# A change to a kernel

A Trainium2 kernel in Tile. Each change is traced through the code before it is run; then its result is given, and at the end why.

## The reference

~~~python
import numpy as np
import jax
import jax.numpy as jnp
def _softmax(x, axis=-1):
    return jax.nn.softmax(x, axis=axis)
def _gelu(x):
    return jax.nn.gelu(x, approximate=True)
def _silu(x):
    return jax.nn.silu(x)
def _sigmoid(x):
    return jax.nn.sigmoid(x)
def _layernorm(x, axis=-1, eps=1e-05):
    m = jnp.mean(x, axis=axis, keepdims=True)
    v = jnp.var(x, axis=axis, keepdims=True)
    return (x - m) / jnp.sqrt(v + eps)
def _scatter_add(tgt, idx, src, axis=0):
    return tgt.at[idx].add(src)
def _segment_sum(src, seg, n):
    return jax.ops.segment_sum(src, seg, n)
kernel_name = 'mk_gnn_preln_d2_gnn_r8_4cfd62'
def setup_inputs(seed: int=0):
    np.random.seed(seed)
    _w = jnp.asarray
    def _rec_inputs():
        import jax
        import jax.numpy as jnp
        _gk = jax.random.key(seed)
        x = -0.0003713 + 1 * jax.random.normal(jax.random.fold_in(_gk, 1), (6250, 128), jnp.float32)
        src = jax.random.randint(jax.random.fold_in(_gk, 2), (200000,), 0, 6250, jnp.int32)
        dst = jnp.minimum((6250 * jax.random.uniform(jax.random.fold_in(_gk, 3), (200000,)) ** 2.0).astype(jnp.int32), 49999)
        _o = jnp.argsort(dst, stable=True)
        src = src[_o]
        dst = dst[_o]
        edge_attr_64 = 0.000102155 + 1.00015 * jax.random.normal(jax.random.fold_in(_gk, 11), (200000, 64), jnp.float32)
        edge_weight = jax.random.uniform(jax.random.fold_in(_gk, 13), (200000,), jnp.float32, 0.0, 0.999999)
        return (x, src, dst, edge_attr_64, edge_weight)
    x, src, dst, edge_attr_64, edge_weight = _rec_inputs()
    def _L0_gnn_setup():
        import jax, jax.numpy as jnp
        import numpy as np
        N_NODES = 12500
        N_EDGES = 62500
        IN_CH = 128
        EDGE_CH = 64
        def _glorot(key, shape):
            fan_in, fan_out = (shape[0], shape[1])
            lim = (6.0 / (fan_in + fan_out)) ** 0.5
            return jax.random.uniform(key, shape, jnp.float32, -lim, lim)
        key = jax.random.key(seed)
        ks = jax.random.split(key, 14)
        x = jax.random.normal(ks[0], (N_NODES, IN_CH), jnp.float32)
        edge_index = jax.random.randint(ks[1], (2, N_EDGES), 0, N_NODES, jnp.int64)
        edge_attr = jax.random.normal(ks[2], (N_EDGES, EDGE_CH), jnp.float32)
        timestamps = jax.random.uniform(ks[3], (N_EDGES,), jnp.float32)
        We1 = _glorot(ks[4], (EDGE_CH, 2 * EDGE_CH))
        be1 = jnp.zeros((2 * EDGE_CH,), jnp.float32)
        We2 = _glorot(ks[5], (2 * EDGE_CH, IN_CH))
        be2 = jnp.zeros((IN_CH,), jnp.float32)
        Wt = _glorot(ks[6], (1, IN_CH))
        bt = jnp.zeros((IN_CH,), jnp.float32)
        Wn1 = _glorot(ks[7], (2 * IN_CH, IN_CH))
        bn1 = jnp.zeros((IN_CH,), jnp.float32)
        Wn2 = _glorot(ks[8], (IN_CH, IN_CH))
        bn2 = jnp.zeros((IN_CH,), jnp.float32)
        return {'x': x, 'edge_index': edge_index, 'edge_attr': edge_attr, 'timestamps': timestamps, 'We1': We1, 'be1': be1, 'We2': We2, 'be2': be2, 'Wt': Wt, 'bt': bt, 'Wn1': Wn1, 'bn1': bn1, 'Wn2': Wn2, 'bn2': bn2}
    _L0_gnn_all = _L0_gnn_setup()
    _L0_gnn_in = {k: v for k, v in _L0_gnn_all.items() if k in ('We1', 'be1', 'We2', 'be2', 'Wt', 'bt', 'Wn1', 'bn1', 'Wn2', 'bn2')}
    del _L0_gnn_all
    def _L1_gnn_setup():
        import jax, jax.numpy as jnp
        import numpy as np
        N_NODES = 6250
        key = jax.random.key(seed)
        ks = jax.random.split(key, 5)
        d_in, d_out = (128, 128)
        x = jax.random.normal(ks[0], (N_NODES, d_in), dtype=jnp.float32)
        edge_index = jax.random.randint(ks[1], (2, 100000), 0, N_NODES, dtype=jnp.int64)
        W1 = jax.random.normal(ks[2], (d_in, d_out), dtype=jnp.float32) * (1.0 / np.sqrt(d_in))
        b1 = jnp.zeros((d_out,), dtype=jnp.float32)
        W2 = jax.random.normal(ks[3], (d_out, d_out), dtype=jnp.float32) * (1.0 / np.sqrt(d_out))
        b2 = jnp.zeros((d_out,), dtype=jnp.float32)
        return {'x': x, 'edge_index': edge_index, 'W1': W1, 'b1': b1, 'W2': W2, 'b2': b2}
    _L1_gnn_all = _L1_gnn_setup()
    _L1_gnn_in = {k: v for k, v in _L1_gnn_all.items() if k in ('W1', 'b1', 'W2', 'b2')}
    del _L1_gnn_all
    return {'x': x, 'src': src, 'dst': dst, 'edge_attr_64': edge_attr_64, 'edge_weight': edge_weight, 'L0_gnn_We1': _L0_gnn_in['We1'], 'L0_gnn_be1': _L0_gnn_in['be1'], 'L0_gnn_We2': _L0_gnn_in['We2'], 'L0_gnn_be2': _L0_gnn_in['be2'], 'L0_gnn_Wt': _L0_gnn_in['Wt'], 'L0_gnn_bt': _L0_gnn_in['bt'], 'L0_gnn_Wn1': _L0_gnn_in['Wn1'], 'L0_gnn_bn1': _L0_gnn_in['bn1'], 'L0_gnn_Wn2': _L0_gnn_in['Wn2'], 'L0_gnn_bn2': _L0_gnn_in['bn2'], 'L1_gnn_W1': _L1_gnn_in['W1'], 'L1_gnn_b1': _L1_gnn_in['b1'], 'L1_gnn_W2': _L1_gnn_in['W2'], 'L1_gnn_b2': _L1_gnn_in['b2']}
def reference(x, src, dst, edge_attr_64, edge_weight, L0_gnn_We1, L0_gnn_be1, L0_gnn_We2, L0_gnn_be2, L0_gnn_Wt, L0_gnn_bt, L0_gnn_Wn1, L0_gnn_bn1, L0_gnn_Wn2, L0_gnn_bn2, L1_gnn_W1, L1_gnn_b1, L1_gnn_W2, L1_gnn_b2):
    import jax
    import jax.numpy as jnp
    def _L0_gnn_ref(x, edge_index, edge_attr, timestamps, We1, be1, We2, be2, Wt, bt, Wn1, bn1, Wn2, bn2):
        import jax, jax.numpy as jnp
        import numpy as np
        N_NODES = 12500
        N_EDGES = 62500
        IN_CH = 128
        EDGE_CH = 64
        def _glorot(key, shape):
            fan_in, fan_out = (shape[0], shape[1])
            lim = (6.0 / (fan_in + fan_out)) ** 0.5
            return jax.random.uniform(key, shape, jnp.float32, -lim, lim)
        ts = timestamps[:, None]
        ef = jax.nn.relu(edge_attr @ We1 + be1) @ We2 + be2
        tw = jax.nn.sigmoid(ts @ Wt + bt)
        ef = ef * tw
        row, col = (edge_index[0], edge_index[1])
        combined = jnp.concatenate([x[row], ef], axis=1)
        msg = jax.nn.relu(combined @ Wn1 + bn1) @ Wn2 + bn2
        out = jax.ops.segment_sum(msg, col, num_segments=x.shape[0])
        return out + x
    def _L1_gnn_ref(x, edge_index, W1, b1, W2, b2):
        import jax, jax.numpy as jnp
        import numpy as np
        N_NODES = 6250
        src, dst = (edge_index[0], edge_index[1])
        agg = jax.ops.segment_sum(x[src], dst, num_segments=x.shape[0])
        h = x + agg
        h = jax.nn.relu(h @ W1 + b1)
        h = h @ W2 + b2
        return jax.nn.relu(h)
    edge_index = jnp.stack([src, dst])
    h = jnp.maximum(_layernorm(x, axis=-1), 0.0)
    x = x + _L0_gnn_ref(h, edge_index, edge_attr_64, edge_weight, L0_gnn_We1, L0_gnn_be1, L0_gnn_We2, L0_gnn_be2, L0_gnn_Wt, L0_gnn_bt, L0_gnn_Wn1, L0_gnn_bn1, L0_gnn_Wn2, L0_gnn_bn2)
    h = jnp.maximum(_layernorm(x, axis=-1), 0.0)
    x = x + _L1_gnn_ref(h, edge_index, L1_gnn_W1, L1_gnn_b1, L1_gnn_W2, L1_gnn_b2)
    return x
_drawn_inputs = setup_inputs
def setup_inputs(seed=0):
    import zlib
    import numpy as np
    out = dict(_drawn_inputs(seed))
    spreads = {'L0_gnn_be1': (0.0, 0.1),
     'L0_gnn_be2': (0.0, 0.1),
     'L0_gnn_bt': (0.0, 0.65),
     'L0_gnn_bn1': (0.0, 0.1),
     'L0_gnn_bn2': (0.0, 0.1),
     'L1_gnn_b1': (0.0, 2.0),
     'L1_gnn_b2': (0.0, 2.0)}
    factors = {'edge_weight': 45.774, 'L0_gnn_Wt': 7.198}
    for name, (base, spread) in spreads.items():
        noise = np.random.default_rng([zlib.crc32(name.encode()), seed]).standard_normal(out[name].shape)
        drawn = base * np.exp(spread * noise) if base else spread * noise
        out[name] = jnp.asarray(drawn.astype(out[name].dtype))
    for name, factor in factors.items():
        out[name] = (out[name] * factor).astype(out[name].dtype)
    return out
~~~

## The kernel

This version passes the check below. Parts that the changes do not touch are left out, as marked.

~~~python
import math
from contextlib import ExitStack
import concourse.bass as bass
import concourse.tile as tile
from concourse import mybir
F32 = mybir.dt.float32
F16 = mybir.dt.float16
I32 = mybir.dt.int32
U8 = mybir.dt.uint8
AF = mybir.ActivationFunctionType
OP = mybir.AluOpType
AX = mybir.AxisListType
PSUM = bass.MemoryType.PSUM
DRAM = bass.MemoryType.DRAM
P = 128
GT = 4
# ... lines 17 to 28 left out
EARLY = 300
# ... lines 30 to 37 left out
        self.lo, self.hi, self.groups, self.wmax = lo, hi, groups, wmax
        self.next_lo = None
class Plan:
    def __init__(self, n_nodes, n_edges):
# ... lines 42 to 45 left out
        self.NG = len(self.groups)
        self.wmax = max(w for _, _, w in self.groups)
        limit = int(KEEP * ET)
        early = min(EARLY, limit // 3)
        blocks, cur, used, t = [], [], 0, 0
        while True:
# ... lines 52 to 55 left out
            if used + w > SE:
# ... lines 57 to 62 left out
                cur, used = [], 0
# ... lines 64 to 70 left out
        while t < limit:
            b0, cur = t, []
# ... lines 73 to 90 left out
        self.p0 = self.pieces(self.groups, [int(c * self.NG) for c in CUTS])
# ... lines 92 to 127 left out
    def pieces(self, groups, cuts):
        cuts = sorted({0, len(groups)} | {c for c in cuts if 0 < c < len(groups)})
        out = []
        for c0, c1 in zip(cuts[:-1], cuts[1:]):
# ... lines 132 to 135 left out
            hi = int(m) + d + w
# ... lines 137 to 153 left out
        for o, ps in ((0, self.p0), (self.o_b, self.pb)):
# ... lines 155 to 173 left out
        rows = np.zeros((3, self.ET), np.int32)
# ... lines 175 to 196 left out
def build(tc, a, out, n_nodes, n_edges):
    nc = tc.nc
    pl = Plan(n_nodes, n_edges)
    NT = (n_nodes + P - 1) // P
    NTF = n_nodes // P
    NREM = n_nodes - NTF * P
    ET, NG, NA, NBG, TA = pl.ET, pl.NG, pl.NA, pl.NBG, pl.TA
# ... lines 204 to 211 left out
    NBL = len(pl.blocks)
    HB = (NT + 1) // 2
    ONE = 512 // NT
    with ExitStack() as ctx:
        consts = ctx.enter_context(tc.tile_pool(name="consts", bufs=1))
        dram = ctx.enter_context(tc.tile_pool(name="dram", bufs=1, space=DRAM))
        gtab = dram.tile([n_nodes, 3 * 64], F32, name="gtab")
        htab = dram.tile([n_nodes, 2 * P], F16, name="htab")
        x1d = dram.tile([n_nodes, P], F32, name="x1d")
# ... lines 221 to 223 left out
        XB = [0] * NBL
# ... lines 225 to 400 left out
        def stats(pool, x4, k, mv, rows=P):
# ... lines 402 to 405 left out
        def normal(h4, x4, k, rs, nm, o, rows=P):
# ... lines 407 to 409 left out
        def node_chunks(a0, a1):
            res, s = [], a0
            while s < a1:
                if s == NTF:
                    res.append((s, 1, NREM))
                    s += 1
                else:
                    k = min(4, min(a1, NTF) - s)
                    res.append((s, k, P))
                    s += k
            return res
        def rows_of(ap, s, k, rows):
            if rows == P:
                return ap[s * P:(s + k) * P, :].rearrange("(j p) c -> p j c", p=P)
            return ap[s * P:s * P + rows, :].rearrange("(j p) c -> p j c", j=1)
        def nodes_in(wp, pp, hv):
            chunks = node_chunks(0, NT)
# ... lines 427 to 434 left out
            def fetch(b):
                for s, k, rows in b:
                    x4 = wp.tile([P, 4, P], F32, name="x4", bufs=nch)
                    nc.sync.dma_start(x4[:rows, :k], rows_of(a["x"], s, k, rows))
                    xs[s] = x4
            def roots(b, mv):
                k, rows = 4 * (len(b) - 1) + b[-1][1], b[0][2]
                v, w, y, u, nm = (wp.tile([P, 8], F32, name=f"nt{i}")[:rows, :k] for i in range(5))
                for i, (s, _, _) in enumerate(b):
                    rsnm[s] = (y, nm, 4 * i)
                if batches.index(b) % 2 == 0 or b is batches[1]:
# ... lines 446 to 452 left out
                for _ in range(3):
# ... lines 454 to 459 left out
            def moments(b, mv):
# ... lines 461 to 463 left out
                todo = [(4 * i + j, xs[s][:rows, j], rows) for i, (s, k, rows) in enumerate(b) for j in range(k)]
                for i in range(len(todo) + 2):
                    if i < len(todo):
                        o, x, rows = todo[i]
                        yield nc.vector.bn_stats(st[:rows, o], x)
                    if i >= 2:
                        o, x, rows = todo[i - 2]
                        yield nc.vector.bn_aggr(mv[:rows, o], st[:rows, o])
            def norms():
                prev = iter(())
                for b in batches + [None]:
                    if b is not None:
# ... lines 476 to 480 left out
                    while live:
                        for it in list(live):
                            if next(it, it) is it:
                                live.remove(it)
                    yield 1
                    if b is not None:
                        prev = roots(b, mv)
            def apply(s, k, rows):
                rs, nm, o = rsnm[s]
                x4 = xs[s]
                for j in range(k):
                    h, r, m = hv[:rows, s + j], rs[:rows, o + j:o + j + 1], nm[:rows, o + j:o + j + 1]
                    if j == 3 and s > 4 and s % 8 == 0:
                        nc.vector.tensor_scalar(h, x4[:rows, j], r, m, op0=OP.mult, op1=OP.add)
                        nc.vector.tensor_scalar(h, h, 0.0, None, op0=OP.max)
                    else:
                        nc.scalar.activation(h, x4[:rows, j], AF.Relu, bias=m, scale=r)
# ... lines 498 to 508 left out
            def store(s, k, rows):
# ... lines 510 to 512 left out
                nc.sync.dma_start(rows_of(gtab, s, k, rows), g4[:rows, :k])
# ... lines 514 to 520 left out
            next(nit)
            next(nit)
            for c in range(nch + 3):
                if c < nch:
                    apply(*chunks[c])
                if c % 2 == 0:
                    next(nit, None)
                if 0 <= c - 1 < nch:
                    turn(*chunks[c - 1])
                    copy(*chunks[c - 1])
                if 0 <= c - 2 < nch:
                    prod(*chunks[c - 2])
                    store(*chunks[c - 2])
                yield 1
        def gather(dst, tab, idx):
            nc.gpsimd.indirect_dma_start(
                out=dst, out_offset=None, in_=tab,
                in_offset=bass.IndirectOffsetOnAxis(ap=idx, axis=0))
        def onehot(dst, w, cols, at=0):
# ... lines 540 to 542 left out
        def newton(v, y, u, nm, mv):
            yield nc.vector.tensor_scalar(v, mv[..., 1], EPS, None, op0=OP.add)
            yield nc.vector.tensor_scalar(y.bitcast(I32), v.bitcast(I32), -0.5, float(0x5F3759DF),
                                          op0=OP.mult, op1=OP.add)
            for _ in range(3):
                yield nc.vector.scalar_tensor_tensor(u, y, -0.5, y, op0=OP.mult, op1=OP.mult)
# ... lines 549 to 554 stand in the diff
        def mid_chunk(wp, pp, get, s, k, rows, h2, tag, q, x4=None):
            hl = h2[:, s:s + k]
            if x4 is None:
                x4 = wp.tile([P, 4, P], F32, name="xm")
                nc.sync.dma_start(x4[:rows, :k], rows_of(a["x"], s, k, rows))
# ... lines 560 to 562 left out
                add_h(x4, s, k, rows, h2)
            st = wp.tile([P, 4, 6], F32, name="stm")
            mv = wp.tile([P, 4, 2], F32, name="mvm")
            for j0 in range(0, k, 2):
                j1 = min(j0 + 2, k)
                yield "p"
                pn = pp.tile([P, 2, P], F32, name="pn", tag=tag)
                for j in range(j0, j1):
                    c = (s + j) * P
# ... lines 572 to 578 stand in the diff
            for j in range(k):
                yield "v"
                nc.vector.bn_aggr(mv[:rows, j], st[:rows, j])
            y, nm = (wp.tile([P, 4], F32, name=f"nm{i}") for i in range(2))
            v, u = (wp.tile([P, 4], F32, name=f"nv{i}") for i in range(2))
            yield "v"
            for _ in newton(*(t[:rows, :k] for t in (v, y, u, nm)), mv[:rows, :k]):
                yield "v"
            h4 = wp.tile([P, 4, P], F32, name="h4b")
            for j in range(k):
                yield "a"
                nc.scalar.activation(h4[:rows, j], x4[:rows, j], AF.Relu,
                                     bias=nm[:rows, j:j + 1], scale=y[:rows, j:j + 1])
            yield "v"
# ... lines 593 to 600 stand in the diff
                nc.vector.tensor_reduce(most[:, s:s + 1], get(1, c, e - c)[0:1], AX.X, OP.max)
        def out_chunk(wp, pp, cols, s, k, rows, h2, xt=None):
            n = (k - 1) * P + rows
            if xt is None:
                x4 = wp.tile([P, 4, P], F32, name="xo")
                nc.sync.dma_start(x4[:rows, :k], rows_of(x1d, s, k, rows))
            else:
                x4 = xt[1][:, s - xt[0]:s - xt[0] + k]
            pt = pp.tile([P, 4, P], F32, name="pt3", tag="o1")
            for j in range(k):
                for i in range(2):
                    nc.tensor.matmul(pt[:, j, :rows], h2[:rows, s + j, i], identh[:rows, :rows],
# ... lines 613 to 631 left out
            nc.vector.scalar_tensor_tensor(y2[:rows, :k], y[:rows, :k], 0.0, x4[:rows, :k],
                                           op0=OP.max, op1=OP.add)
            nc.sync.dma_start(rows_of(out, s, k, rows), y2[:rows, :k])
        def regs(engine, i, k, top):
            _, vals = nc.values_load_multi_w_load_instructions(
# ... lines 637 to 640 left out
        def edges_main(h2, late):
            with ExitStack() as c2:
# ... lines 643 to 646 left out
                mp = c2.enter_context(tc.tile_pool(name="emid", bufs=2))
                pA = c2.enter_context(tc.tile_pool(name="epA", bufs=1, space=PSUM))
                pK = c2.enter_context(tc.tile_pool(name="epK", bufs=1, space=PSUM))
                c2.enter_context(tc.manual_schedule())
                ld, st, todo = {}, {}, []
                asz = max(p.hi - p.lo for p in pl.p0)
                cur = {}
                clear = []
                def ready_piece(i):
                    p = pl.p0[i]
                    k = pl.p0[i - 1].hi - p.lo if i else 0
                    t = ap.tile([P, 2, asz], F32, name="acc")
                    cur["next"] = t
                    for part in range(2):
                        for c in range(k, p.hi - p.lo, 256):
                            e = min(c + 256, p.hi - p.lo)
                            clear.append(lambda part=part, c=c, e=e: nc.vector.memset(t[:, part, c:e], 0.0))
                def open_piece(i):
                    while clear:
                        clear.pop(0)()
                    p, t = pl.p0[i], cur["next"]
                    if i:
                        q, old = pl.p0[i - 1], cur["acc"]
                        k = q.hi - p.lo
                        nc.vector.tensor_copy(t[:, :, 0:k], old[:, :, p.lo - q.lo:p.lo - q.lo + k])
                    cur.update(i=i, acc=t)
# ... lines 673 to 679 stand in the diff
                    e = lp.tile([64, LD * GT * P], F32, name="ea")
                    nc.sync.dma_start(e[:, 0:c1 - c0], a["eaT"][:, c0:c1])
                    tb = lp.tile([P, LD * GT * P], F32, name="tb")
# ... lines 683 to 697 left out
                def first(g):
# ... lines 699 to 702 left out
                    d["p1"] = pA.tile([P, GT * P], F32, name="p1", tag="p1")
# ... lines 704 to 709 left out
                def second(g):
                    d = st[g]
                    n = d["n"]
                    p = pA.tile([P, GT * P], F32, name="pb2")
# ... lines 714 to 726 left out
                LAST = int(UNTIL * NG)
                G3 = min(t for t, _, w in pl.agroups[pl.ND:] + [(TA, 0, NT)] if w > ONE) // GT
                def ring():
                    turn["at"] = (turn["at"] + 1) % (3 if FIRST * NG - 4 < cur["g"] < G3 else 4)
# ... lines 731 to 734 left out
                def blk_of(b):
# ... lines 736 to 738 left out
                    return r.rearrange("p (x w) -> p x w", x=NT)
                def one_hots(g):
                    t0, k, _ = groups[g]
# ... lines 742 to 744 left out
                    for t in range(t0, t0 + k):
                        w = tile_of[t][4]
                        n = NT * w
# ... lines 748 to 751 left out
                    if tile_of[t0 + k - 1][1] >= pl.ND - 1:
                        C = wp.tile([P, GT, NT], F16, name="C", bufs=3)
                        onehot(C[:, :k], NT, key2[:, t0:t0 + k], 1)
# ... lines 755 to 757 left out
                def count(g, j):
                    if not 0 <= g < NG or j >= groups[g][1] or groups[g][0] + j >= TA:
# ... lines 760 to 767 left out
                    xm = NT if w <= ONE else HB
                    parts = [(0, xm)] + ([(xm, NT)] if xm < NT else [])
                    if t == t0:
                        kst["ps"] = [ring() for _ in parts]
                    ps = kst["ps"]
                    last = t == t0 + n - 1
                    for c, (x0, x1) in enumerate(parts):
                        nc.tensor.matmul(ps[c][:, :(x1 - x0) * w], obs[t], R[:, x0 * w:x1 * w],
                                         start=(t == t0), stop=(last and not (dense and t == t0)))
                        if dense and t == t0:
                            nc.tensor.matmul(
                                ps[c][:, :(x1 - x0) * w].rearrange("p (x w) -> p x w", w=w)[:, :, 0],
                                obs[t - 1], hot[t - 1][1][:, x0:x1], start=False, stop=last)
# ... lines 781 to 795 left out
                    for (x0, x1), q in zip(parts, ps):
                        nc.scalar.activation(
                            blk[:, x0:x1, at], q[:, :(x1 - x0) * w].rearrange("p (x w) -> p x w", w=w), AF.Copy)
                    if kst["i"] == len(pl.blocks[b]):
                        for c in range(8):
                            stores.append((b, blk, NT * c // 8, NT * (c + 1) // 8))
                stores = []
                def store():
                    if stores:
                        b, blk, x0, x1 = stores.pop(0)
                        nc.sync.dma_start(cnt[b][:, x0 * wide[b]:x1 * wide[b]],
                                          blk[:, x0:x1].rearrange("p x w -> p (x w)"))
                def ready():
                    return min([c[2] for c in active] + [c[1] for c in todo] + [pl.p0[cur["i"]].lo // P])
                def early():
                    for b in range(pl.NE, NBL):
                        while b >= kst["b"] or any(x[0] == b for x in stores):
                            yield 0
                        xe = min(ready(), (LAST - cur["g"] - 4) // EVERY)
                        if xe < 4:
                            return
                        p = banks[3][:, 0:SW]
                        prev = None
                        for x in range(xe + 1):
                            if x < xe:
                                if x % 4 == 0:
                                    n = min(4, xe - x)
                                    u = wp.tile([P, 4, SW], U8, name="eu")
                                    nc.sync.dma_start(u[:, 0:n].rearrange("p x w -> p (x w)"),
                                                      cnt[b][:, x * SW:(x + n) * SW])
                                    if x == 0:
                                        yield 1
                                f = wp.tile([P, SW], F16, name="ef16")
                                if x % 2:
                                    nc.vector.tensor_copy(f, u[:, x % 4])
                                else:
                                    nc.scalar.activation(f, u[:, x % 4], AF.Copy)
                            if prev is not None:
                                for i in range(2):
                                    nc.tensor.matmul(p, h2[:, x - 1, i], prev, start=(x == 1 and i == 0),
                                                     stop=(x == xe and i == 1))
                            prev = f
                            yield 1
                        t = wp.tile([P, SW], F32, name="part")
                        nc.scalar.activation(t, p, AF.Copy)
                        nc.sync.dma_start(part[b], t)
                        XB[b] = xe
                def again():
                    n = MORE * SW
                    slots = []
                    for r in raws[1:]:
                        for o in range(0, NT * SW - 3 * n + 1, 3 * n):
# ... lines 848 to 850 left out
                    def ahead():
                        for b in range(pl.NE, NBL):
                            if XB[b]:
                                continue
                            if cur["last"]:
                                return
                            x1 = min(ready(), NTF)
                            for x in range(0, x1, MORE):
                                yield b, x, min(x + MORE, x1), x1
# ... lines 860 to 862 left out
                    while True:
                        while len(plan) < k + LA:
                            c = next(src, None)
                            if c is None:
                                break
                            plan.append(c)
                            b, x0, x1, _ = c
                            t, _ = slots[(len(plan) - 1) % len(slots)]
                            nc.sync.dma_start(t[:, 0:x1 - x0].rearrange("p x w -> p (x w)"),
                                              cnt[b][:, x0 * SW:x1 * SW])
                            if len(plan) > LA:
                                break
                        for i in ([k + LW] if k else range(LW + 1)):
                            if i < len(plan):
                                b, x0, x1, _ = plan[i]
                                t, f = slots[i % len(slots)]
                                m = 2 if cur["end"] else 1
                                if m:
                                    nc.vector.tensor_copy(f[:, 0], t[:, 0])
                                if x1 - x0 > m:
                                    nc.scalar.activation(f[:, m:x1 - x0], t[:, m:x1 - x0], AF.Copy)
                        if k == len(plan):
                            return
                        b, x0, x1, xe = plan[k]
                        if x0 == 0:
                            p = banks[b % 2][:, 0:SW]
                        f = slots[k % len(slots)][1]
                        for x in range(x0, x1):
                            for i in range(2):
                                nc.tensor.matmul(p, h2[:, x, i], f[:, x - x0], start=(x == 0 and i == 0),
                                                 stop=(x + 1 == xe and i == 1))
                        XB[b] = x1
                        k += 1
                        if x1 == xe:
# ... lines 897 to 899 left out
                        yield x1 == xe
                def mix(g, j0):
                    if not 0 <= g < NG:
                        return
                    d = st[g]
                    if j0 == 0:
                        d["pz"] = pA.tile([P, GT, P], F32, name="pz")
# ... lines 907 to 914 left out
                def act(g):
                    d = st[g]
                    k = d["k"]
                    d["hi"] = wp.tile([P, GT, P], F16, name="hi")
                    nc.scalar.activation(d["hi"][:, :k], d["z"][:, :k], AF.Relu)
                def low(g):
                    d = st[g]
                    k = d["k"]
                    d["lo"] = wp.tile([P, GT, P], F16, name="lo")
                    nc.vector.scalar_tensor_tensor(d["lo"][:, :k], d["z"][:, :k], 0.0, d["hi"][:, :k],
# ... lines 925 to 930 left out
                def seg(g):
                    d = st[g]
                    k, w = d["k"], d["w"]
                    p = pA.tile([P, 2, WMAX], F32, name="ps", tag="ps")
                    for j in range(k):
                        nc.tensor.matmul(p[:, 0, :w], d["hi"][:, j], d["S"][:, j, :w],
                                         start=(j == 0), stop=False)
                        nc.tensor.matmul(p[:, 0, :w], d["lo"][:, j], d["S"][:, j, :w],
                                         start=False, stop=(j == k - 1))
# ... lines 940 to 942 left out
                    d["ps"] = p
                def put(g):
                    d = st.pop(g)
                    w, p = d["w"], d["ps"]
                    pc = pl.p0[cur["i"]]
                    i = g - pc.groups[0]
                    if i % 4 == 0:
                        cur["regs"] = regs(DVE, g, min(4, pc.groups[1] - g), pc.hi - pc.lo - pc.wmax)
                    v, acc = cur["regs"][i % 4], cur["acc"]
                    nc.vector.tensor_add(acc[:, :, bass.ds(v, w)], acc[:, :, bass.ds(v, w)],
                                         p[:, :, :w])
                    if g + 4 == pc.groups[1] and g + 4 < NG:
                        ready_piece(cur["i"] + 1)
                    if g + 1 == pc.groups[1]:
                        close_piece()
                        if g + 1 < NG:
                            open_piece(cur["i"] + 1)
                def run(f, g):
# ... lines 961 to 979 stand in the diff
                            c[3] -= c[1] == "p"
                            c[1] = next(c[0], None)
                            if c[1] is None:
# ... lines 983 to 989 stand in the diff
                load(0)
                for g in range(NG + 5):
                    cur.update(end=g >= NG, last=g >= NG + 2, g=g)
                    most = 1 if groups[min(g, NG - 1)][0] < TA else 2
                    if g % LD == 0 and (g // LD + 1) * LD < NG:
# ... lines 995 to 1015 left out
                    tick("a", most)
                    count(g - 3, 2)
                    if FIRST * NG < g < G3 and g % EVERY == 0:
# ... lines 1019 to 1025 stand in the diff
                    tick("v", most)
                    run(pre, g - 2)
                    tick("v", most)
                    run(seg, g - 3)
                    if g == NG - 12:
                        for i in range(FIRSTS):
                            nc.sync.dma_start(places[i], cnt[0][:, i * STEP * SE:(i + 1) * STEP * SE].bitcast(U8))
# ... lines 1033 to 1042 stand in the diff
                    store()
                for _ in late:
                    pass
                n = 0
                while todo or active or clear:
                    if not active:
                        tick("dvap", 4)
                    for _ in range(len(active)):
                        c = active[0]
# ... lines 1052 to 1061 stand in the diff
                LA, LW = len(places), 4
                fp = c2.enter_context(tc.tile_pool(name="afull", bufs=LW + 2))
                gp = c2.enter_context(tc.tile_pool(name="agath", bufs=GB))
                wp = c2.enter_context(tc.tile_pool(name="awork", bufs=2))
# ... lines 1066 to 1070 left out
                todo, active = [], []
                acca = cp.tile([P, pl.CA + SW], F32, name="acca")
                accb = [cp.tile([P, p.hi - p.lo], F32, name=f"accb{i}") for i, p in enumerate(pl.pb)]
                zeros = cp.tile([P, SW], F32, name="zeros")
                s = pl.pb[0].lo // P
                xt = (s, cp.tile([P, NT - s, P], F32, name="xt"))
                cur = {"b": 0}
                done = set()
                def keep_rows():
                    s = xt[0]
                    nc.sync.dma_start(xt[1][:, 0:NTF - s], rows_of(x1d, s, NTF - s, P))
                    if NREM:
                        nc.sync.dma_start(xt[1][:NREM, NTF - s:], rows_of(x1d, NTF, 1, NREM))
                def emit(p, t, lo, hi):
                    for s, k, rows in node_chunks(lo // P, hi // P):
                        n = (k - 1) * P + rows
                        todo.append((t[:, s * P - p:s * P - p + n], s, k, rows))
                def join():
# ... lines 1089 to 1094 left out
                    emit(p.lo, accb[0], p.lo, p.next_lo)
                def finish_b():
                    i = cur["b"]
                    p = pl.pb[i]
                    if i + 1 < len(pl.pb):
                        q = pl.pb[i + 1]
                        k = p.hi - q.lo
                        nc.vector.tensor_add(accb[i + 1][:, 0:k], accb[i + 1][:, 0:k],
                                             accb[i][:, q.lo - p.lo:q.lo - p.lo + k])
                    cur["b"] += 1
# ... lines 1105 to 1107 left out
                    else:
                        emit(p.lo, accb[i], p.lo, p.next_lo)
                steps = [(b, x0, min(x0 + STEP, NT)) for b in range(NBL) for x0 in range(XB[b], NT, STEP)]
                counts, bytes8, parts = {}, {}, {}
                def load(i):
                    if i >= len(steps):
                        return
                    b, x0, x1 = steps[i]
                    w = wide[b]
                    t = places[i % LA]
                    if b < pl.NE:
                        t = t.bitcast(F16)
# ... lines 1120 to 1126 stand in the diff
                    if i not in bytes8:
                        return
                    t, n = bytes8.pop(i), steps[i][2] - steps[i][1]
# ... lines 1130 to 1135 left out
                def pool_load(g):
                    t0, k, w = pl.bgroups[g]
                    H4 = gp.tile([P, GT, 2, P], F16, name="H4")
                    for j in range(k):
                        gather(H4[:, j].rearrange("p a c -> p (a c)"), htab, srcT[:, t0 + j:t0 + j + 1])
# ... lines 1141 to 1152 left out
                def pool_put(g):
                    w, p = pl.bgroups[g][2], gb.pop(g)
                    pc, t = pl.pb[cur["b"]], accb[cur["b"]]
                    i = g - pc.groups[0]
                    if i % 4 == 0:
                        cur["regs"] = regs(DVE, pl.o_b + g, min(4, pc.groups[1] - g), pc.hi - pc.lo - pc.wmax)
                    v = cur["regs"][i % 4]
# ... lines 1160 to 1162 left out
                def block_put(b, p):
                    if b < pl.NE:
                        g0 = pl.o_a + sum(len(x) for x in pl.blocks[:b])
# ... lines 1166 to 1171 left out
                    else:
                        lo, hi = pl.blo[b], pl.bhi[b]
                        (v,) = regs(DVE, pl.o_k + b, 1, hi - lo)
                        to = acca[:, lo:hi + SW][:, bass.ds(v, SW)]
                        if XB[b]:
# ... lines 1177 to 1179 left out
                        if b + 1 == NBL:
# ... lines 1181 to 1183 left out
                    if b + 1 < NBL:
                        nxt = pl.blo[b + 1] if b + 1 >= pl.NE else 0
                        emit(0, acca, cur.get("end", 0), nxt)
                        cur["end"] = max(cur.get("end", 0), nxt)
                    else:
                        emit(0, acca, cur.get("end", 0), pl.pb[0].lo)
                        done.add("a")
                        join()
                def side(most=1):
                    while len(active) < most and todo:
                        c = todo.pop(0)
                        active.append(out_chunk(wp, pO, *c, h2, xt if c[1] >= xt[0] else None))
                    spent = 0.0
                    for it in list(active):
                        t = next(it, None)
                        if t is None:
                            active.remove(it)
                        spent += t or 0.0
# ... lines 1202 to 1207 stand in the diff
                while pg < min(NBG, GB):
                    pool_load(pg)
                    pg += 1
                for i in range(LW):
                    widen(i)
                prev, p = None, None
# ... lines 1214 to 1219 stand in the diff
                        rows = P if x < NTF else NREM
                        for j in range(2):
                            nc.tensor.matmul(p[:, 0:w], h2[:rows, x, j], t[:rows, x - x0, :],
                                             start=(x == XB[b] and j == 0), stop=(x == NT - 1 and j == 1))
                    now += 2 * (x1 - x0) * w / 2400.0
                    while pt < mm:
# ... lines 1226 to 1239 left out
                    if x0 == XB[b] and prev is not None:
                        block_put(b - 1, prev[:, 0:SW])
                    else:
                        now += side()
                        next(sp, None)
# ... lines 1245 to 1247 left out
                while pt < NBG or todo or active or prev is not None:
                    late = now > TG * NBG + LAG
                    while pt < mm:
# ... lines 1251 to 1255 left out
                    if mm < NBG and (late or TG * (mm + 1) + LAG < now or not (todo or active)):
# ... lines 1257 to 1259 left out
                    if prev is not None:
                        block_put(NBL - 1, prev[:, 0:SW])
# ... lines 1262 to 1264 left out
                for _ in sp:
                    pass
        def spread(acc, wp, pp, t, hi, lo, deg):
# ... lines 1268 to 1274 left out
            for c in range(NC):
# ... lines 1276 to 1278 left out
                nc.tensor.matmul(p, hi, s, start=True, stop=False)
# ... lines 1280 to 1287 left out
        def edges_general(acc):
            with tc.tile_pool(name="fw", bufs=1) as wp, \
                    tc.tile_pool(name="fpp", bufs=1, space=PSUM) as pp:
                nc.vector.memset(acc, 0.0)
                with tc.For_i(0, ET, 1) as t:
# ... lines 1293 to 1316 left out
                    hi = wp.tile([P, P], F16, name="fhi")
                    nc.scalar.activation(hi, z, AF.Relu)
                    lo = wp.tile([P, P], F16, name="flo")
                    nc.vector.scalar_tensor_tensor(lo, z, 0.0, hi, op0=OP.max, op1=OP.subtract)
                    spread(acc, wp, pp, t, hi, lo, True)
        def agg_general(acc):
            with tc.tile_pool(name="gw", bufs=1) as wp, \
                    tc.tile_pool(name="gpp", bufs=1, space=PSUM) as pp:
# ... lines 1325 to 1331 left out
        hp = ctx.enter_context(tc.tile_pool(name="h2p", bufs=1))
# ... lines 1333 to 1336 left out
        h2 = hp.tile([P, NT, 2, P], F16, name="h2")
# ... lines 1338 to 1344 left out
        with ExitStack() as c2:
            wp = c2.enter_context(tc.tile_pool(name="n1", bufs=2))
            pp = c2.enter_context(tc.tile_pool(name="n1p", bufs=3, space=PSUM))
# ... lines 1348 to 1381 left out
        with tc.If(flag != 0):
            with tc.tile_pool(name="facc", bufs=1) as fa:
                acc = fa.tile([P, 2, NC * 512], F32, name="facc")
                h2 = fa.tile([P, NT, 2, P], F16, name="fh2")
                for s, k, rows in node_chunks(0, NT):
                    with tc.tile_pool(name="n0", bufs=1) as wp:
                        x4 = wp.tile([P, 4, P], F32, name="x0")
# ... lines 1389 to 1397 left out
                with tc.tile_pool(name="n2", bufs=2) as wp, \
                        tc.tile_pool(name="n2p", bufs=2, space=PSUM) as pp:
# ... lines 1400 to 1403 left out
                with tc.tile_pool(name="n3", bufs=2) as wp, \
                        tc.tile_pool(name="n3p", bufs=2, space=PSUM) as pp:
# ... lines 1406 to 1435 left out
    rows = [np.asarray(ins[n]) for n in ("We2", "Wn1", "Wn2", "W1", "W2")]
    rows[1] = rows[1][P:]
# ... lines 1438 to 1451 left out
~~~

## The check

Each version is built for the chip and then run in the instruction-level simulator with its race detector on. The run must end, and the outputs must be finite and agree with the reference within bounds. A version can fail by a data race, a semaphore race, a deadlock, NaN or inf, wrong values, a read of memory that it has not written, or a refusal by the build. The simulator fills memory that was never written with NaN and refuses most reads of bytes that still belong to an earlier tile. Tile gives a tile its slot at its first write; tiles of one tag take their slots in the order in which the code first writes them, while other ready work may be reordered; a deadlock over slots is found when the kernel is built.

## Change 1, to the kernel above

~~~diff
--- before.py
+++ after.py
@@ -549,6 +549,12 @@
                 yield nc.vector.tensor_mul(u, u, v)
                 yield nc.vector.scalar_tensor_tensor(y, u, 1.5, y, op0=OP.add, op1=OP.mult)
             yield nc.vector.scalar_tensor_tensor(nm, mv[..., 0], -1.0, y, op0=OP.mult, op1=OP.mult)
+        def put_rows(q, tab, s, k, rows, t):
+            m = min(k, NTF - s) if rows == P else k
+            if m:
+                q.dma_start(rows_of(tab, s, m, rows), t[:rows, :m])
+            if m < k:
+                q.dma_start(rows_of(tab, NTF, 1, NREM), t[:NREM, m:k])
         def add_h(x4, s, k, rows, h2):
             h = h2[:, s:s + k].rearrange("p j a c -> p j (a c)").bitcast(F32)
             nc.vector.tensor_add(x4[:rows, :k], x4[:rows, :k], h[:rows])
@@ -572,7 +578,7 @@
                     nc.tensor.matmul(pn[:rows, j - j0], get(0, c, rows), wn2, start=True, stop=False)
                     nc.tensor.matmul(pn[:rows, j - j0], get(1, c, rows)[0:1], bn2r, start=False, stop=True)
                 nc.vector.tensor_add(x4[:rows, j0:j1], pn[:rows, :j1 - j0], x4[:rows, j0:j1])
-            q.dma_start(rows_of(x1d, s, k, rows), x4[:rows, :k])
+            put_rows(q, x1d, s, k, rows, x4)
             for j in range(k):
                 yield "v"
                 nc.vector.bn_stats(st[:rows, j], x4[:rows, j])
@@ -593,8 +599,7 @@
             nc.vector.tensor_copy(hl[:rows, :, 0], h4[:rows, :k])
             yield "v"
             nc.vector.tensor_sub(hl[:rows, :, 1], h4[:rows, :k], hl[:rows, :, 0])
-            q.dma_start(rows_of(htab, s, k, rows),
-                        hl[:rows].rearrange("p j a c -> p j (a c)"))
+            put_rows(q, htab, s, k, rows, hl.rearrange("p j a c -> p j (a c)"))
             c, e = max(s * P, pl.blo[pl.NE]), (s + k - 1) * P + rows
             if c < e:
                 yield "v"
@@ -673,7 +678,8 @@
                 def close_piece():
                     p, t = pl.p0[cur["i"]], cur["acc"]
                     get = lambda r, c, n: t[:, r, c - p.lo:c - p.lo + n]
-                    for s, k, rows in node_chunks(p.lo // P, p.next_lo // P):
+                    chunks = last_chunks() if p is pl.p0[-1] else node_chunks(p.lo // P, p.next_lo // P)
+                    for s, k, rows in chunks:
                         todo.append((get, s, k, rows))
                 def load(L):
                     c0, c1 = L * LD * GT * P, min((L + 1) * LD * GT * P, EPAD)
@@ -961,19 +967,30 @@
                     if 0 <= g < NG:
                         f(g)
                 active, held = [], {}
+                def last_chunks():
+                    p = pl.p0[-1]
+                    c = node_chunks(p.lo // P, p.next_lo // P)
+                    if len(c) > 1 and c[-1][2] < P and c[-2][1] < 4 and p.hi >= NT * P:
+                        s, k, _ = c[-2]
+                        c[-2:] = [(s, k + 1, P)]
+                    return c
                 def hold():
-                    p = pl.p0[-1]
-                    for s, k, rows in node_chunks(p.lo // P, p.next_lo // P)[-2:]:
-                        t = mp.tile([P, k, P], F32, name=f"xl{s}", bufs=1)
-                        nc.sync.dma_start(t[:rows], rows_of(a["x"], s, k, rows))
-                        held[s] = (t, s, k, rows)
+                    s, k, rows = last_chunks()[-1]
+                    t = mp.tile([P, k, P], F32, name="xl", bufs=1)
+                    m = k if rows < P else min(k, NTF - s)
+                    if m:
+                        nc.sync.dma_start(t[:rows, :m], rows_of(a["x"], s, m, rows))
+                    if m < k:
+                        nc.vector.memset(t[:, m:k], 0.0)
+                        nc.sync.dma_start(t[:NREM, m:k], rows_of(a["x"], NTF, 1, NREM))
+                    held[s] = (t, s, m, rows), (t[:, m:k], s + m, k - m, NREM)
                 def tick(kinds, most=1):
                     if clear and "v" in kinds:
                         clear.pop(0)()
                         return True
                     while len(active) < most and todo:
                         c = todo.pop(0)
-                        it = mid_chunk(mp, pA, *c, h2, "ps", nc.sync, held.get(c[1], (None,))[0])
+                        it = mid_chunk(mp, pA, *c, h2, "ps", nc.sync, held[c[1]][0][0] if c[1] in held else None)
                         active.append([it, next(it), c[1], (c[2] + 1) // 2])
                     for c in active:
                         if c[1] in kinds:
@@ -983,7 +1000,7 @@
                                 active.remove(c)
                             return True
                     return False
-                more, whole, soon = None, True, early()
+                more, soon = None, early()
                 cur.update(g=0, last=False)
                 ready_piece(0)
                 open_piece(0)
@@ -1019,7 +1036,7 @@
                         next(soon, 0)
                     if (g - 4) * GT > TA and not stores and g < NG - STOP:
                         more = more or again()
-                        whole = next(more, True)
+                        next(more, None)
                     mix(g - 2, 0)
                     mix(g - 2, 2)
                     count(g - 3, 3)
@@ -1033,10 +1050,11 @@
                     if g == NG - 6:
                         hold()
                     if g == NG - 2:
-                        for c in held.values():
-                            add_h(*c, h2)
-                    if g >= NG and not whole:
-                        whole = next(more, True)
+                        for c in sum(held.values(), ()):
+                            if c[2]:
+                                add_h(*c, h2)
+                    if g >= NG and more:
+                        next(more, None)
                     next(late, None)
                     store()
                 while stores:
@@ -1052,10 +1070,10 @@
                         if tick("dvap", 4) and c in active:
                             active.append(active.pop(0))
                     n += 1
-                    if n % 3 == 0 and not whole and not todo and all(c[3] <= 0 for c in active):
-                        whole = next(more, True)
-                while not whole:
-                    whole = next(more, True)
+                    if n % 3 == 0 and more and not todo:
+                        next(more, None)
+                for _ in more or ():
+                    pass
         def agg_main(h2):
             with ExitStack() as c2:
                 GB = 9
@@ -1120,7 +1138,8 @@
                     (counts if b < pl.NE else bytes8)[i] = t.rearrange("p (x w) -> p x w", w=w)
                     if i >= FIRSTS:
                         nc.sync.dma_start(t[:, 0:(x1 - x0) * w], cnt[b][:, x0 * w:x1 * w])
-                    if x0 and x0 == XB[b]:
+                def load_part(b):
+                    if b < NBL and XB[b]:
                         parts[b] = cp.tile([P, SW], F32, name="cp", bufs=3)
                         nc.sync.dma_start(parts[b], part[b])
                 def widen(i):
@@ -1202,6 +1221,7 @@
                     return spent
                 TG, LAG = 4.0, 9.0
                 now, pg, mm, pt = 0.0, 0, 0, 0
+                load_part(0)
                 for i in range(LA):
                     load(i)
                 sp = verdict(cp, pO)
@@ -1214,6 +1234,7 @@
                 for i, (b, x0, x1) in enumerate(steps):
                     if x0 == XB[b]:
                         prev, p = p, pK.tile([P, 512], F32, name="pc")
+                        load_part(b + 1)
                     t = counts.pop(i)
                     w = wide[b]
                     for x in range(x0, x1):
~~~

### Trace

1. The hunks in order.
 - `put_rows` is new. It splits a DRAM store into full tiles plus the remainder tile.
 - `mid_chunk` stores to `x1d` and `htab` through `put_rows`.
 - `close_piece` takes its chunks from `last_chunks()` for the last piece.
 - `last_chunks` may merge the remainder tile into the chunk before it. `hold` keeps one tile `xl` instead of two and adds a DVE memset. `tick` looks up `held[c[1]][0][0]`.
 - `whole` is gone; `more` is stepped until it is exhausted, and the `c[3]` condition goes from the drain.
 - At `NG - 2`, `add_h` runs on pairs of tuples.
 - `load_part(b)` replaces the `cp` load inside `load(i)`. It is called for 0 and then for `b + 1` at each block's first step.

2. Sizes. With 6250 nodes, `NT` = 49, `NTF` = 48 and `NREM` = 106. `node_chunks(a0, 49)` gives chunks of 4 up to tile 48, a shorter one if (48 - a0) % 4 is nonzero, then (48, 1, 106).

3. `put_rows`. An ordinary chunk (s, 4, 128) with s + 4 ≤ 48 has m = 4, so one DMA covers the same range as before. The chunk (48, 1, 106) has m = k = 1, also one DMA. A merged chunk such as (46, 3, 128) has m = 2: `rows_of(tab, 46, 2, 128)` covers rows 5888 to 6143, and `rows_of(tab, 48, 1, 106)` with `t[:106, 2:3]` covers 6144 to 6249. Every row is written once and none is out of bounds. `hl.rearrange(...)` gives [P, k, 256] F16, which matches `htab`.

4. Does the merged chunk read accumulator columns that do not exist or were never written? For tile 48, `get(0, 6144, 128)` ends at column 6272 - p.lo. The merge demands `p.hi >= NT * P`, which is 6272, and `acc` has `asz` ≥ hi - lo columns. `ready_piece` memsets columns k to hi - lo and `open_piece` copies 0 to k, so all 6272 - lo are written. Columns 6250 and up hold finite values.

5. Shapes in the merge. `c[-2][1] < 4` bounds k + 1 at 4, so `xm`-sized tiles, `stm`, `mvm`, `h4b` and the loop over `pn` in steps of 2 all fit. With k = 3, j0 = 0 and 2; the second trip uses one column of `pn`.

6. Rows 106 to 127 of tile 48 in `x4`: who writes them? `hold` does `nc.vector.memset(t[:, m:k], 0.0)` over all 128 partitions, then a DMA into `t[:NREM, m:k]`. The two overlap, and Tile orders them as a write after write on one tile. `add_h` touches `[:rows]` of the full tiles, then `[:NREM]` of the remainder through `t[:, m:k]` and `s + m`. So the padding rows stay 0, their variance is near 0 plus `EPS`, and the Newton steps stay finite. They land only in `h2[106:, 48]`; the printed matmuls of the last tile read `h2[:rows]` with `rows = NREM`.

7. Lookup order. `hold` runs at g = NG - 6 and the additions at NG - 2. The last `put` closes the last piece only in the later iterations, so `mid_chunk` gets `x4` with `h` already added and skips its own `add_h`. `held` is keyed by the s of `last_chunks()[-1]`, the same call that `close_piece` makes, so keys agree. A chunk that is not held takes the `x4 is None` branch, which loads `x` and calls `add_h` before `hl` is overwritten.

8. If no merge happens, `hold` forms `t[:, k:k]`, an empty slice, in the second tuple. It is never given to an instruction, because `if c[2]` skips it. Whether forming it is refused is not printed, nor are `CUTS` and the lines that give `m`, `d` and `w` for `hi`; with a merge the slice is not empty. This remains a small open risk.

9. `most[:, s:s + 1]` for s = 48 is no longer written after a merge. Even without it, only chunk starts with `c < e` are written, so the other columns must come from elsewhere; the initialising line is left out. The merged reduction runs to e = 6272, so the remainder's degrees are counted in column s.

10. `more` now runs to its end. Can a block be left half summed, or started twice? `ahead` tests `cur["last"]` only before a block, and its inner loop yields every chunk up to x1. The generator returns only at `k == len(plan)` with the source dry. `for _ in more or ()` drains it, so each begun block reaches `x1 == xe`; the part store itself is in left-out lines just after. Thus `XB[b]` ends at its full `xe`. `ready()` is evaluated when the block is planned and takes the minimum of the active, todo and open-piece starts, so the h2 tiles below it have been emitted. A value of 0 yields no chunk. `last` becomes true at NG + 2, so new blocks stop.

11. Banks and order in the drain. Consecutive blocks use `banks[b % 2]`, and counting has ended by then since `(g - 4) * GT > TA` with `stores` empty started the generator. The `c[3]` test carried no semaphore; without it, matmuls of `again` interleave with those of `mid_chunk`, in another PSUM pool. Their casts are issued `LW` trips earlier, so on each in-order engine the producer stands ahead of the consumer. No cycle forms.

12. `load_part`. At block b's first step, `cp` for b + 1 is requested. Live are b - 1 (put after this step's matmuls), b and b + 1: three tiles for `bufs=3`. The slot of b - 2 was released by `block_put(b - 2, ...)` in block b - 1's first step. Since `XB` is at most 48, every block has at least one step, so no block is skipped; with a single step x0 = 48 the same count holds. `load_part(NBL)` is stopped by `b < NBL`. `part[b]` is a DRAM tile written earlier, and the read is tracked. Moving the load out of the lookahead stops several short blocks from claiming more than three slots.

13. Space: `xl` has at most 4 × 128 fp32 columns, where two tiles stood before; no growth.

14. Weighing. The riskiest new access is the full-width read of tile 48, closed by `p.hi >= NT * P` together with the memsets of `acc` and `xl`. The extra blocks end complete because the generator is drained. What remains is the empty slice when nothing merges, and left-out lines. The forecast is a pass.

Verdict before the run: it passes the check (chance of passing: 79 in 100).

### Result

The version gave wrong values.

~~~text
output 0 (6250, 128): relative error 3.784e-01 (under 2e-2 is asked for); farthest at (2614, 66): 2005.912353515625 for 24.218429565429688
~~~

## Trying a fix

The message reports finite but wrong sums: 2005.91 for 24.22 at row 2614, in tile 20, so not in the merged remainder tile. In `again`, once `cur["end"]` is true, `m` is 2. ScalarE casts `f[:, m:x1 - x0]`, from column 2 on, but VectorE casts only `f[:, 0]`. Column 1 keeps what the reused slot held, and the matmul for `x = x0 + 1` multiplies `h2` by those stale counts. Casts run `LW` plan entries ahead. The old `whole` stopped at the end of the begun block, so chunks cast after NG likely belonged to blocks then abandoned. The change's `if g >= NG and more:` and `for _ in more or ():` now use them and store their parts. VectorE has to cast all `m` columns, clipped to the chunk. Casting there keeps the draining and the engine split.

~~~diff
--- before.py
+++ after.py
@@ -884,6 +884,6 @@
                                 t, f = slots[i % len(slots)]
                                 m = 2 if cur["end"] else 1
-                                if m:
-                                    nc.vector.tensor_copy(f[:, 0], t[:, 0])
+                                mv = min(m, x1 - x0)
+                                nc.vector.tensor_copy(f[:, 0:mv], t[:, 0:mv])
                                 if x1 - x0 > m:
                                     nc.scalar.activation(f[:, m:x1 - x0], t[:, m:x1 - x0], AF.Copy)
~~~

With `mv = min(m, x1 - x0)`, VectorE and ScalarE together write each column from 0 to `x1 - x0` exactly once, including chunks of one or two tiles, so every matmul operand in a drained block is fresh. No tile or slot is added, and `t` is read only where its DMA wrote. The left-out layout of `slots` against `places`, filled at NG - 12, could still hide a second fault, as could the left-out part store. Chance of passing: 83 in 100.

The patched version passed the check.

The run confirms that clipping VectorE's share to `mv` and writing all its columns cures the wrong values; the patched version was not run on a chip. It adds no instruction and keeps the draining of `more`, so it gives up nothing of the change. That each drained block stores its part rests on left-out lines, and the run does not show which drained chunk was wrong. No other printed cast splits its columns this way.

## Why change 1 failed

The rule that decides the case: when two engines share one cast, their column ranges must together cover every column that the matmuls read. It comes from the code, from `for x in range(x0, x1)` with `f[:, x - x0]`. Before the change the passing kernel held the same split, but `whole` let at most the open block finish after `NG`. That was no full protection: a chunk of that block cast after `NG` would have met the same gap, and whether the open block had any such chunk rests on left-out lines and sizes. On a chip the same instructions would leave the same column unwritten (not run).

The trace in hindsight. Step 11 went wrong: "Their casts are issued `LW` trips earlier, so on each in-order engine the producer stands ahead of the consumer." It checked when the casts are issued and never which columns they cover. Step 10 likewise followed each block until `x1 == xe` and took completeness of the loop for completeness of the data. Step 14 built on this with "The extra blocks end complete because the generator is drained." The lines were printed: one cast traced with `cur["end"]` true, for a chunk of two or more tiles, would have shown the gap. The trace noticed that `more` now runs to its end, which is the phase where that branch of `m` matters.

Step 11 also placed `banks` in another PSUM pool, though its allocation is not printed; the result does not turn on it. The build was not refused, so the empty slice that step 8 left open, if it was formed at all, did not stop it.

To carry over. When a change lets a generator run on in a phase where it used to stop, evaluate every flag-dependent branch inside it for that phase, and check that the engines' shares of a split copy together cover each column the matmuls read.
